# A change to a kernel

A Trainium2 kernel in Tile. Each change is traced through the code before it is run; then its result is given, and at the end why.

## The reference

~~~python
import numpy as np
import jax
import jax.numpy as jnp
def _softmax(x, axis=-1):
    return jax.nn.softmax(x, axis=axis)
def _gelu(x):
    return jax.nn.gelu(x, approximate=True)
def _silu(x):
    return jax.nn.silu(x)
def _sigmoid(x):
    return jax.nn.sigmoid(x)
def _layernorm(x, axis=-1, eps=1e-05):
    m = jnp.mean(x, axis=axis, keepdims=True)
    v = jnp.var(x, axis=axis, keepdims=True)
    return (x - m) / jnp.sqrt(v + eps)
def _scatter_add(tgt, idx, src, axis=0):
    return tgt.at[idx].add(src)
def _segment_sum(src, seg, n):
    return jax.ops.segment_sum(src, seg, n)
kernel_name = 'mk_cond_resid_d2_seqx_r4_6b2098'
def setup_inputs(seed: int=0):
    np.random.seed(seed)
    _w = jnp.asarray
    def _rec_inputs():
        import jax
        import jax.numpy as jnp
        _rk = jax.random.key(seed)
        x = -0.0003929 + 0.9999 * jax.random.normal(jax.random.fold_in(_rk, 1), (128, 64, 256), jnp.float32)
        _lenS = 64 - jax.random.randint(jax.random.fold_in(_rk, 7), (128,), 0, max(1, 64 // 4) + 1, jnp.int32)
        _lenS2 = 64 - jax.random.randint(jax.random.fold_in(_rk, 8), (128,), 0, max(1, 64 // 4) + 1, jnp.int32)
        itok_B_0_2 = jax.random.randint(jax.random.fold_in(_rk, 11), (128,), 0, 3, jnp.int32)
        condB_zX = jax.random.uniform(jax.random.fold_in(_rk, 12), (128,), jnp.float32, 0.0, 0.983423)
        condB_zY = jax.random.uniform(jax.random.fold_in(_rk, 13), (128,), jnp.float32, 0.0, 0.979075)
        condB_zR = jax.random.uniform(jax.random.fold_in(_rk, 14), (128,), jnp.float32, 0.0, 0.9968)
        return (x, itok_B_0_2, condB_zX, condB_zY, condB_zR)
    x, itok_B_0_2, condB_zX, condB_zY, condB_zR = _rec_inputs()
    def _L0_cond_setup():
        import jax, jax.numpy as jnp
        import numpy as np
        B, S, D, F, E = (8, 512, 256, 1024, 5)
        def _dense(x, wi_, wo_):
            return jax.nn.relu(x @ wi_) @ wo_
        key = jax.random.key(seed)
        ks = jax.random.split(key, 9)
        sc = 0.02
        return {'hidden_states': jax.random.normal(ks[0], (B, S, D), jnp.float32), 'type_label': jax.random.randint(ks[1], (B,), 0, E, jnp.int32), 'wi': jax.random.normal(ks[2], (E, D, F), jnp.float32) * sc, 'wo': jax.random.normal(ks[3], (E, F, D), jnp.float32) * sc, 'swi': jax.random.normal(ks[4], (2, D, F), jnp.float32) * sc, 'swo': jax.random.normal(ks[5], (2, F, D), jnp.float32) * sc, 'g1': jax.random.normal(ks[6], (3 * D, D), jnp.float32) * sc, 'g2': jax.random.normal(ks[7], (D, 3), jnp.float32) * sc}
    _L0_cond_all = _L0_cond_setup()
    _L0_cond_in = {k: v for k, v in _L0_cond_all.items() if k in ('wi', 'wo', 'swi', 'swo', 'g1', 'g2')}
    del _L0_cond_all
    def _L1_cond_setup():
        import jax, jax.numpy as jnp
        import numpy as np
        key = jax.random.key(seed)
        k1, k2, k3, k4 = jax.random.split(key, 4)
        B, H, W = (64, 256, 256)
        return {'y': jax.random.uniform(k1, (B, H, W), dtype=jnp.float32), 'zX': jax.random.uniform(k2, (B, 1), dtype=jnp.float32), 'zY': jax.random.uniform(k3, (B, 1), dtype=jnp.float32), 'zR': jax.random.uniform(k4, (B, 1), dtype=jnp.float32), 'dx': 1, 'dy': 1}
    _L1_cond_all = _L1_cond_setup()
    _L1_cond_in = {k: v for k, v in _L1_cond_all.items() if k in ()}
    del _L1_cond_all
    return {'x': x, 'itok_B_0_2': itok_B_0_2, 'condB_zX': condB_zX, 'condB_zY': condB_zY, 'condB_zR': condB_zR, 'L0_cond_wi': _L0_cond_in['wi'], 'L0_cond_wo': _L0_cond_in['wo'], 'L0_cond_swi': _L0_cond_in['swi'], 'L0_cond_swo': _L0_cond_in['swo'], 'L0_cond_g1': _L0_cond_in['g1'], 'L0_cond_g2': _L0_cond_in['g2']}
def reference(x, itok_B_0_2, condB_zX, condB_zY, condB_zR, L0_cond_wi, L0_cond_wo, L0_cond_swi, L0_cond_swo, L0_cond_g1, L0_cond_g2):
    import jax
    import jax.numpy as jnp
    def _L0_cond_ref(hidden_states, type_label, wi, wo, swi, swo, g1, g2):
        import jax, jax.numpy as jnp
        import numpy as np
        B, S, D, F, E = (8, 512, 256, 1024, 5)
        def _dense(x, wi_, wo_):
            return jax.nn.relu(x @ wi_) @ wo_
        x = hidden_states
        s0 = _dense(x, swi[0], swo[0])
        s1 = _dense(x, swi[1], swo[1])
        wi_sel = wi[type_label]
        wo_sel = wo[type_label]
        h = jax.nn.relu(jnp.einsum('bsd,bdf->bsf', x, wi_sel))
        eo = jnp.einsum('bsf,bfd->bsd', h, wo_sel)
        gate_in = jnp.concatenate([eo[:, 0], s0[:, 0], s1[:, 0]], axis=-1)
        w = jax.nn.softmax(jax.nn.relu(gate_in @ g1) @ g2, axis=-1)
        w = w[:, :, None, None]
        return eo * w[:, 0] + s0 * w[:, 1] + s1 * w[:, 2]
    def _L1_cond_ref(y, zX, zY, zR, dx, dy):
        import jax, jax.numpy as jnp
        import numpy as np
        yp_x = jnp.pad(y, ((0, 0), (0, 0), (1, 1)), mode='reflect')
        lap_x = (yp_x[:, :, :-2] - 2.0 * y + yp_x[:, :, 2:]) / (dx * dx)
        yp_y = jnp.pad(y, ((0, 0), (1, 1), (0, 0)), mode='reflect')
        lap_y = (yp_y[:, :-2, :] - 2.0 * y + yp_y[:, 2:, :]) / (dy * dy)
        du_dt = zX[:, :, None] * lap_x + zY[:, :, None] * lap_y + zR[:, :, None] * y * (1.0 - y)
        return du_dt
    x = x + _L0_cond_ref(x, itok_B_0_2, L0_cond_wi, L0_cond_wo, L0_cond_swi, L0_cond_swo, L0_cond_g1, L0_cond_g2)
    x = x + _L1_cond_ref(x, condB_zX[:, None], condB_zY[:, None], condB_zR[:, None], 1, 1)
    return x
_drawn_inputs = setup_inputs
def setup_inputs(seed=0):
    import zlib
    import numpy as np
    out = dict(_drawn_inputs(seed))
    spreads = {}
    factors = {'L0_cond_g1': 8.0, 'L0_cond_g2': 8.0}
    for name, (base, spread) in spreads.items():
        noise = np.random.default_rng([zlib.crc32(name.encode()), seed]).standard_normal(out[name].shape)
        drawn = base * np.exp(spread * noise) if base else spread * noise
        out[name] = jnp.asarray(drawn.astype(out[name].dtype))
    for name, factor in factors.items():
        out[name] = (out[name] * factor).astype(out[name].dtype)
    return out
~~~

## The kernel

This version passes the check below. Parts that the changes do not touch are left out, as marked.

~~~python
from contextlib import ExitStack
import concourse.bass as bass
import concourse.tile as tile
from concourse import mybir
from concourse._compat import with_exitstack
from concourse.masks import make_identity
F32 = mybir.dt.float32
F32R = mybir.dt.float32r
I32 = mybir.dt.int32
AF = mybir.ActivationFunctionType
ALU = mybir.AluOpType
AX = mybir.AxisListType
SP = mybir.EngineType.SP
P = 128
B, S, D, F = 128, 64, 256, 1024
NE = 5
NF = F // P
NQ = NF // 2
NB = 4
NU = B // NB + NE * (NB - 1) // NB
NSLOT = NU * NB
NQUAD = (B // NB - 3 * NE + 3) // 4
NPAIR = (B // NB - NE + 2) // 2
NBIG = NPAIR - 2 * NQUAD
NSURE = B // NB + 1 - 2 * NPAIR
HALF = NBIG - 1
UH = 2 * NPAIR + NSURE - 1
GROUPS = [(2 * NB * g, 2 * NB) for g in range(2 * NQUAD, NPAIR)] + [(u * NB, NB) for u in range(2 * NPAIR, UH)]
GROUPS.insert(HALF, (UH * NB, NB // 2))
NRUN = len(GROUPS)
GROUPS += [(u * NB, NB) for u in range(UH, NU)]
NG = len(GROUPS)
ST = 4
NT = S // ST
NP = NT // 2
N = ST * B
LAG = 2
EI = 100
NWARM = 8
# ... lines 40 to 42 left out
def cond_resid_kernel(ctx: ExitStack, tc: tile.TileContext, xg, xs, xn, itok, z, we, ws, g1, g2, out):
    nc = tc.nc
    const = ctx.enter_context(tc.tile_pool(name="const", bufs=1))
    wpool = ctx.enter_context(tc.tile_pool(name="wpool", bufs=8))
    win = ctx.enter_context(tc.tile_pool(name="win", bufs=2))
    pool4 = ctx.enter_context(tc.tile_pool(name="pool4", bufs=25))
    small = ctx.enter_context(tc.tile_pool(name="small", bufs=16))
    opool = ctx.enter_context(tc.tile_pool(name="opool", bufs=4))
    ppool = ctx.enter_context(tc.tile_pool(name="ppool", bufs=6, space=bass.MemoryType.PSUM))
    pseed = ctx.enter_context(tc.tile_pool(name="pseed", bufs=2, space=bass.MemoryType.PSUM))
    dram = ctx.enter_context(tc.tile_pool(name="dram", bufs=1, space=bass.MemoryType.DRAM))
    eo_d = dram.tile([NSLOT * NT, ST * D], F32, name="eo_d")
    sh_d = dram.tile([4, P, ST * D], F32, name="sh_d")
    wo_d = [dram.tile([P, 2 * 2 * D], F32, name=f"wo_d{i}") for i in range(2 * NQ)]
    wi_d = [dram.tile([P, 2, 7, P], F32, name=f"wi_d{i}") for i in range(2 * NQ)]
    def psum(name):
        return ppool.tile([P, 512], F32, tag="ps", name=name)
    def seeded(name):
        return pseed.tile([P, 512], F32, tag="pb", name=name)
    def slot4(name, dtype=F32R):
        return pool4.tile([P, 2, 512], dtype, tag="t4", name=name)
    def slot2(name, dtype=F32):
        return small.tile([P, 512], dtype, tag="s2", name=name)
    def mm(out_ap, lhsT, rhs, start, stop):
        tc.keep_in_program_order(
            nc.tensor.matmul(out_ap, lhsT=lhsT, rhs=rhs, start=start, stop=stop, skip_group_check=True)
        )
    class Ordered:
        on = False
        def __init__(self, engine):
            self.engine = engine
        def __getattr__(self, name):
            call = getattr(self.engine, name)
            def keep(*args, **kwargs):
                ins = call(*args, **kwargs)
                return tc.keep_in_program_order(ins) if Ordered.on else ins
            return keep
    vec, act, gps = (Ordered(engine) for engine in (nc.vector, nc.scalar, nc.gpsimd))
    def in_order(on):
        Ordered.on = on
    def dma(dst, src):
        tc.keep_in_program_order(nc.sync.dma_start(dst, src))
    def split(dst_hi, dst_lo, src, lo_eng):
        act.activation(dst_hi, src, AF.Copy)
        lo_eng.tensor_tensor(dst_lo, src, dst_hi.bitcast(F32), ALU.subtract)
    wsr, wop, wip = {}, {}, {}
    def load_ws(u, c0=0, c1=512):
        if u not in wsr:
            wsr[u] = slot4(f"wsr{u}", F32)
        e, q = divmod(u, NQ)
        dma(wsr[u][:, :, c0:c1], ws[e, :, 2 * q : 2 * q + 2, c0:c1])
    def slotw(name, shape, dtype):
        return wpool.tile(shape, dtype, tag="wo", name=name)
    def load_raw(u, src):
        wsr[u] = slotw(f"wsr{u}", [P, 2, 512], F32)
        dma(wsr[u], src)
    def split_wo(u):
        wop[u] = slotw(f"wo{u}", [P, 2, 2, D], F32R)
        split(wop[u][:, :, 0, :], wop[u][:, :, 1, :], wsr[u][:, :, 256:512], vec)
    def flat_wo(u):
        return wop[u].rearrange("p a b c -> p (a b c)").bitcast(F32)
    def keep_wo(u):
        dma(wo_d[u], flat_wo(u))
    def load_wo(u):
        wop[u] = slotw(f"wo{u}", [P, 2, 2, D], F32R)
        dma(flat_wo(u), wo_d[u])
    wsum = {}
    def sum_wi(u, eng):
        r = wsr[u]
        s = wsum[u] = slot2(f"wsum{u}")
        s1, s2, s3, s4 = (s[:, i * P : (i + 1) * P] for i in range(4))
        a11, a12, a21, a22 = (r[:, i, j * P : (j + 1) * P] for i in range(2) for j in range(2))
        eng.tensor_tensor(s1, a21, a22, ALU.add)
        eng.tensor_tensor(s2, s1, a11, ALU.subtract)
        eng.tensor_tensor(s3, a11, a21, ALU.subtract)
        eng.tensor_tensor(s4, a12, s2, ALU.subtract)
    def split_wi(u, parts=(0, 1)):
        r = wsr[u]
        if 0 in parts:
            wip[u] = win.tile([P, 2, 7, P], F32R, tag="w", name=f"wi{u}")
        w, a22 = wip[u], r[:, 1, P : 2 * P]
        blocks = ((A11, A22, r[:, 0, 0:256]), (A22, S1, a22)), ((S1, S4 + 1, wsum[u]),)
        for part in parts:
            for b0, b1, src in blocks[part]:
                dst = w[:, :, b0:b1, :].rearrange("p h b c -> p h (b c)")
                split(dst[:, 0, :], dst[:, 1, :], src, vec)
    def keep_wi(u):
        dma(wi_d[u], wip[u].bitcast(F32))
    def load_wi(n, q):
        u = (n % 2) * NQ + q
        w = win.tile([P, 2, 7, P], F32R, tag="w", name=f"wi{n}_{q}")
        dma(w.bitcast(F32), wi_d[u])
        wip[n * NQ + q] = w
    xraw, xop, xsum = {}, {}, {}
    def load_x(p, order=((0, 0), (1, 0), (0, 1), (1, 1))):
        for k, l in order:
            xraw[p, k, l] = slot2(f"xr{p}_{k}{l}")
            dma(xraw[p, k, l], xs[2 * p + l, :, k, :])
    def by_batch(ap):
        return ap.rearrange("p (j s) -> p j s", s=S)
    def sum_x(p, i, eng):
        b11, b12, b21, b22 = (xraw[p, k, l] for k in range(2) for l in range(2))
        like = by_batch if p >= EI else (lambda ap: ap)
        x = xsum[p, i] = slot2(f"xt{p}_{i}")
        a, b = {
            T1: lambda: (b12, b11),
            T2: lambda: (b22, like(xsum[p, T1])),
            T3: lambda: (b22, b12),
            T4: lambda: (b21, like(xsum[p, T2])),
        }[i]()
        eng.tensor_tensor(like(x), a, b, ALU.subtract)
    def split_x(p, i, eng):
        src = {B11: (0, 0), B21: (1, 0), B22: (1, 1)}
        src = xraw[(p,) + src[i]] if i in src else xsum[p, i]
        x = xop[p, i] = slot4(f"x{p}_{i}")
        like = by_batch if p >= EI and i in (B11, B21, B22) else (lambda ap: ap)
        split(like(x[:, 0, :]), like(x[:, 1, :]), src, eng)
    def behind(first, dst, load):
        gps.tensor_copy(dst[..., 0:1], first[..., 0:1])
        load()
    def load_ws_behind(first, u, c0, c1):
        if u not in wsr:
            wsr[u] = slot4(f"wsr{u}", F32)
        behind(first, wsr[u][:, 0, c0:c1], lambda: load_ws(u, c0, c1))
# ... lines 167 to 179 left out
    idle = small.tile([P, 512], mybir.dt.bfloat16, tag="s2", name="idle")
# ... lines 181 to 185 left out
    it_i = const.tile([P, 1], I32, name="it_i")
    nc.gpsimd.dma_start(it_i, itok)
    zt = const.tile([P, 3], F32, name="zt")
    g1t = opool.tile([P, ST + 2, D], F32, tag="yb", name="g1t")
    g2t = const.tile([P, 2, 3], F32, name="g2t")
    ident = const.tile([P, P], F32, name="ident")
    tab = const.tile([1, NSLOT + NU + 1], I32, name="tab")
    gidx = const.tile([P, NT], I32, name="gidx")
    gone = const.tile([P, 1], I32, name="gone")
    def order_batches():
        make_identity(nc, ident)
        tri = const.tile([P, P], F32, name="tri")
# ... lines 198 to 201 left out
        ones = const.tile([P, P], F32, name="ones")
        gps.memset(ones, 1.0)
        tables = slot2("below"), slot2("part")
        below, part = (t[:, 0 : 16 * NE * NE].rearrange("p (a b) -> p a b", b=4 * NE) for t in tables)
# ... lines 206 to 210 left out
        io_i = const.tile([P, NSLOT], I32, name="io_i")
        gps.iota(io_i, pattern=[[1, NSLOT]], base=0, channel_multiplier=0)
        io = const.tile([P, NSLOT], F32, name="io")
        vec.tensor_copy(io, io_i)
        bc_i = const.tile([P, 1], I32, name="bc_i")
        gps.iota(bc_i, pattern=[[0, 1]], base=0, channel_multiplier=1)
        bc = const.tile([P, 1], F32, name="bc")
        vec.tensor_copy(bc, bc_i)
        it = const.tile([P, 1], F32, name="it")
        vec.tensor_copy(it, it_i)
        vec.tensor_scalar(it, it, 0.0, float(NE - 1), ALU.max, ALU.min)
        oh = const.tile([P, NE], F32, name="oh")
# ... lines 223 to 227 left out
        rank = const.tile([P, NE], F32, name="rank")
        vec.tensor_copy(rank, pm[:, 0:NE])
        cnt = const.tile([P, NE], I32, name="cnt")
        vec.tensor_scalar(cnt, pm[:, NE : 2 * NE], float(NB - 1), None, ALU.add)
        cntb = const.tile([P, NE], I32, name="cntb")
        vec.tensor_scalar(cntb, cnt, -NB, None, ALU.bitwise_and)
        size = const.tile([P, 4, NE], F32, name="size")
        upto = const.tile([P, 4, NE], F32, name="upto")
# ... lines 236 to 248 left out
        base = const.tile([P, 4 * NE + 1], F32, name="base")
        vec.memset(base[:, 0:1], 0.0)
        vec.tensor_reduce(base[:, 1:], part, AX.X, ALU.add)
        shift = const.tile([P, 4, NE], F32, name="shift")
# ... lines 253 to 257 left out
        inside = const.tile([P, 3, NE], F32, name="inside")
# ... lines 259 to 263 left out
        slot = const.tile([P, 1], F32, name="slot")
        vec.tensor_reduce(slot, rank, AX.X, ALU.add)
        gf = const.tile([P, NT], F32, name="gf")
        slot16 = const.tile([P, 1], F32, name="slot16")
# ... lines 268 to 271 left out
        own = const.tile([P, NSLOT], F32, name="own")
# ... lines 273 to 276 left out
        ge = [const.tile([1, NU], F32, name=f"ge{i}") for i in range(4)]
        gt = const.tile([1, NU], F32, name="gt")
# ... lines 279 to 298 left out
    def clear_spare():
        zero = pool4.tile([P, ST * D], F32, tag="t4", name="zero")
        gps.memset(zero, 0.0)
        r0, r1 = UH * NB * NT, NSLOT * NT
        for r in range(r0, r1, P):
            n = min(P, r1 - r)
            dma(eo_d[r : r + n, :], zero[:n, :])
    graw, gw, gxr, gx, gval = {}, {}, {}, {}, {}
    spare = {}
    def own(g, key, make):
        if g < NRUN:
            return make()
        if key not in spare:
            spare[key] = make()
        return spare[key]
    def group_tile(g, shape, dtype, name):
        pool, tag = (pool4, "t4") if GROUPS[g][1] > NB else (small, "s2")
        return own(g, name, lambda: pool.tile(shape, dtype, tag=tag, name=f"{name}{g}"))
    def load_batches(s0, n, dst):
        for j0 in range(0, n, NB):
            _, vals = nc.values_load_multi_w_load_instructions(
                tab[0:1, s0 + j0 : s0 + j0 + NB], engines=(SP,), min_val=0, max_val=B - 1,
                skip_runtime_bounds_check_because="the table's entries are bounded on the chip",
            )
            for j in range(min(NB, n)):
                dma(dst(j0 + j), xg[bass.ds(vals[j], 1), :, :].rearrange("o p k -> p (o k)"))
    def load_group_x(g):
        s0, n = GROUPS[g]
        xr = gxr[g] = group_tile(g, [P, n, 2 * S], F32, "gxr")
        load_batches(s0, n, lambda j: xr[:, j, :])
    def expert_of(slot):
        u = slot // NB
        return nc.values_load(
            tab[0:1, NSLOT + u : NSLOT + u + 1], engines=(SP,), min_val=0, max_val=NE - 1,
            skip_runtime_bounds_check_because="the table's entries are bounded on the chip",
        )
    def group_expert(g):
        gval[g] = expert_of(GROUPS[g][0])
    def load_fours(n):
        s0 = (n - EI) * 4 * NB
        gval[n] = expert_of(s0)
        if n == EI:
            load_we(n, 0)
        xr = [opool.tile([P, ST + 2, D], F32, tag="yb", name=f"xr{n}_{l}") for l in range(2)]
        xr = [t.rearrange("p r d -> p (r d)")[:, 0 : 4 * S * NB].rearrange("p (j c) -> p j c", c=2 * S) for t in xr]
        load_batches(s0, 4 * NB, lambda j: xr[j // (2 * NB)][:, j % (2 * NB), :])
        for k in range(2):
            for l in range(2):
                xraw[n, k, l] = xr[l][:, :, k * S : (k + 1) * S]
    def load_we(n, q):
        load_raw(n * NQ + q, we[bass.ds(gval[n], 1), :, 2 * q : 2 * q + 2, :].rearrange("o p f c -> p (o f) c"))
    def load_group_w(g):
        group_expert(g)
        for h in range(NQ):
            r = own(g, ("raw", h), lambda: slot4(f"gwr{g}_{h}", F32))
            dma(r, we[bass.ds(gval[g], 1), :, 2 * h : 2 * h + 2, :].rearrange("o p f c -> p (o f) c"))
            graw[g, 2 * h], graw[g, 2 * h + 1] = r[:, 0, :], r[:, 1, :]
    def load_group(g):
        load_group_w(g)
        load_group_x(g)
    def load_first_group():
        load_group_x(0)
        group_expert(0)
        for f in range(NF):
            graw[0, f] = slot2(f"gwr0_{f}")
            dma(graw[0, f], we[bass.ds(gval[0], 1), :, f, :].rearrange("o p c -> p (o c)"))
    def split_group_x(g):
        hi = group_tile(g, [P, 2, GROUPS[g][1], S], F32R, "gxh")
        lo = group_tile(g, [P, 2, GROUPS[g][1], S], F32R, "gxl")
        src = gxr.pop(g).rearrange("p j (k s) -> p k j s", k=2)
        act.activation(hi, src, AF.Copy)
        gps.tensor_tensor(lo, src, hi.bitcast(F32), ALU.subtract)
        gx[g] = (hi.rearrange("p k j s -> p k (j s)"), lo.rearrange("p k j s -> p k (j s)"))
    def split_group_w(g, f):
        w = own(g, ("w", f), lambda: slot4(f"gw{g}_{f}"))
        split(w[:, 0, :], w[:, 1, :], graw[g, f], vec)
        gw[g, f] = w
    eot, yb, sh = {}, {}, {}
    wgt = const.tile([P, 3], F32, name="wgt")
    cz = const.tile([P, 3], F32, name="cz")
    gate_in = {}
    def gather(dst, src, idx):
        nc.gpsimd.indirect_dma_start(
            out=dst, out_offset=None, in_=src, in_offset=bass.IndirectOffsetOnAxis(ap=idx, axis=0)
        )
    def load_eo(t):
        eot[t] = pool4.tile([P, ST * D], F32, tag="t4", name=f"eo{t}")
        gather(eot[t], eo_d[:, :], gidx[:, t : t + 1])
    def load_y(t):
        yb[t] = opool.tile([P, ST + 2, D], F32, tag="yb", name=f"yb{t}")
        dma(yb[t][:, 2:, :], xn[:, t * ST : (t + 1) * ST, :])
    def load_gate():
        eog = small.tile([P, D], F32, tag="s2", name="eog")
        gather(eog, eo_d.rearrange("r (s d) -> (r s) d", d=D)[:, :], gone)
        gate_in["eo"] = eog
    def load_sh(t):
        for j in range(2):
            sh[t, j] = pool4.tile([P, ST, D], F32, tag="t4", name=f"sh{t}_{j}")
            dma(sh[t, j].rearrange("p s d -> p (s d)"), sh_d[2 * t + j])
    def load_row():
        row = gate_in["row"] = small.tile([P, 2, D], F32, tag="s2", name="row")
        for j in range(2):
            dma(row[:, j, :], sh_d[j, :, 0:D])
    def gate_shared():
        g = gate_in["s"] = small.tile([P, 4, P], F32, tag="s2", name="gis")
        pt = psum("pt_s")
        for i in range(4):
            tc.keep_in_program_order(
                nc.tensor.transpose(
                    pt[:, i * P : (i + 1) * P], gate_in["row"][:, i // 2, (i % 2) * P : (i % 2 + 1) * P], ident
                )
            )
        vec.tensor_copy(g.rearrange("p i c -> p (i c)"), pt)
    def gate_expert():
        g = gate_in["e"] = small.tile([P, 2, P], F32, tag="s2", name="gie")
        pt = psum("pt_e")
        for i in range(2):
            tc.keep_in_program_order(
                nc.tensor.transpose(pt[:, i * P : (i + 1) * P], gate_in["eo"][:, i * P : (i + 1) * P], ident)
            )
        vec.tensor_copy(g.rearrange("p i c -> p (i c)"), pt[:, 0 : 2 * P])
    def gate_hidden(src, blocks, name):
        ph = psum(name)
        for m in range(2):
            for i, block in enumerate(blocks):
                rhs = gate_in[src][:, i, :]
                mm(ph[:, m * P : (m + 1) * P], g1t[:, block, m * P : (m + 1) * P], rhs, i == 0, i == len(blocks) - 1)
        return ph[:, 0 : 2 * P]
    def gate_hidden_s():
        gate_in["hs"] = small.tile([P, 2 * P], F32, tag="s2", name="ghs")
        vec.tensor_copy(gate_in["hs"], gate_hidden("s", range(2, 6), "pgs"))
    def gate_hidden_e():
        gh = gate_in["h"] = small.tile([P, 2, P], F32, tag="s2", name="gh")
        flat = gh.rearrange("p m c -> p (m c)")
        vec.tensor_tensor(flat, gate_hidden("e", range(2), "pge"), gate_in["hs"], ALU.add)
        vec.tensor_scalar(flat, flat, 0.0, None, ALU.max)
    def gate_weights():
# ... lines 436 to 438 left out
        nmx = const.tile([P, 1], F32, name="nmx")
        lg = const.tile([P, 3], F32, name="lg")
# ... lines 441 to 444 left out
        sm = const.tile([P, 1], F32, name="sm")
# ... lines 446 to 448 left out
    def step_factors():
        vec.tensor_add(cz[:, 0:1], zt[:, 0:1], zt[:, 1:2])
        vec.tensor_scalar(cz[:, 0:1], cz[:, 0:1], -2.0, 1.0, ALU.mult, ALU.add)
        vec.tensor_add(cz[:, 0:1], cz[:, 0:1], zt[:, 2:3])
        vec.tensor_scalar(cz[:, 1:2], zt[:, 2:3], -1.0, None, ALU.mult)
        vec.tensor_scalar(cz[:, 2:3], zt[:, 1:2], 2.0, None, ALU.mult)
    def add_y(t, src, j, rows):
        y = yb[t][:, 2 + rows[0] : 2 + rows[-1] + 1, :]
        vec.scalar_tensor_tensor(y, src, wgt[:, j : j + 1], y, ALU.mult, ALU.add)
    def start_y(t, half):
        e = eot[t].rearrange("p (s d) -> p s d", d=D)
        add_y(t, e[:, 2 * half : 2 * half + 2, :], 0, (2 * half, 2 * half + 1))
    def halo(t):
        if t == 0:
            act.activation(yb[0][:, 1:2, :], yb[0][:, 3:4, :], AF.Copy)
        else:
            act.activation(yb[t][:, 0:2, :], yb[t - 1][:, ST : ST + 2, :], AF.Copy)
    dif = {}
    def half_rows(t, half):
        if t == 0:
            return (2, 2) if half == 0 else (4, 1)
        if t == NT - 1:
            return (1, 2) if half == 0 else (3, 1)
        return (1 + 2 * half, 2)
    def edges(dst, c, eng):
        if eng is act:
            act.activation(dst[..., 0 : D : D - 1], c[..., 1 : D - 1 : D - 3], AF.Copy, scale=2.0)
        else:
            eng.tensor_scalar(dst[..., 0 : D : D - 1], c[..., 1 : D - 1 : D - 3], 2.0, None, ALU.mult)
    def diffuse_a(t, half, eng=gps, edge=gps):
        y = yb[t]
        r0, n = half_rows(t, half)
        c = y[:, r0 : r0 + n, :]
        a, b, q = (small.tile([P, 2, D], F32, tag="s2", name=f"l{k}{t}_{r0}") for k in "abq")
        dif[t, half] = a[:, :n, :], b[:, :n, :], q[:, :n, :], c
        act.activation(q[:, :n, :], c, AF.Identity, bias=cz[:, 0:1], scale=cz[:, 1:2])
        eng.tensor_tensor(a[:, :n, 1 : D - 1], c[:, :, 0 : D - 2], c[:, :, 2:D], ALU.add)
        edges(a[:, :n, :], c, edge)
        eng.tensor_tensor(b[:, :n, :], y[:, r0 - 1 : r0 - 1 + n, :], y[:, r0 + 1 : r0 + 1 + n, :], ALU.add)
    def diffuse_b(t, half, step):
        a, b, q, c = dif[t, half]
        if step == 0:
            vec.tensor_mul(q, q, c)
        elif step == 1:
            vec.scalar_tensor_tensor(q, a, zt[:, 0:1], q, ALU.mult, ALU.add)
        else:
            vec.scalar_tensor_tensor(q, b, zt[:, 1:2], q, ALU.mult, ALU.add)
            diffuse_end(t, half)
    def diffuse_end(t, half):
        a, b, q, c = dif.pop((t, half))
        r0, n = half_rows(t, half)
        s0 = ST * t + r0 - 2
        dma(out[:, s0 : s0 + n, :], q)
    ha, hb, accs, late = {}, {}, {}, []
    def tokens(n):
        return n if n >= EI else n // 2
    def product(dst, w, i, x, start, stop):
        for j, (wp, xp) in enumerate(((0, 0), (0, 1), (1, 0))):
            mm(dst, w[:, wp, i, :], x[:, xp, :], start and j == 0, stop and j == 2)
    def hidden(store, key, src):
        h = slot4(f"h{key[0]}_{key[1]}{'ab'[store is hb]}")
        act.activation(h[:, 0, :], src, AF.Relu)
        vec.scalar_tensor_tensor(h[:, 1, :], src, 0.0, h[:, 0, :].bitcast(F32), ALU.max, ALU.subtract)
        store[key] = h
    def run(work):
        for w in work:
            w()
    def finish_late():
        run(late)
        late.clear()
    def unit(n, q, gaps, hooks):
# ... lines 520 to 522 left out
        pa = psum(f"pa{n}_{q}")
        pb = seeded(f"pb{n}_{q}")
        product(pa, w, A11, xop[p, B11], True, False)
        act.activation(pb, pa, AF.Copy)
        finish_late()
        run(gaps[0])
        run(hooks[0])
        product(pb, w, S2, xop[p, T2], False, False)
        product(pa, w, A12, xop[p, B21], False, True)
        u2 = slot2(f"u2_{n}_{q}")
        act.activation(u2, pb, AF.Copy)
        hidden(ha, (n, f), pa)
        run(gaps[1])
        run(hooks[1])
        product(pb, w, S3, xop[p, T3], False, False)
        pd = psum(f"pd{n}_{q}")
        product(pd, w, S1, xop[p, T1], True, False)
        u3 = slot2(f"u3_{n}_{q}")
        act.activation(u3, pb, AF.Copy)
        c22 = slot2(f"c22_{n}_{q}")
        vec.tensor_tensor(c22, pd, u3, ALU.add)
        run(gaps[2])
        run(hooks[2])
        product(pb, w, A22, xop[p, T4], False, True)
        product(pd, w, S4, xop[p, B22], False, True)
        hidden(hb, (n, f + 1), c22)
        hidden(ha, (n, f + 1), pb)
        vec.tensor_tensor(pd, pd, u2, ALU.add)
        late.append(lambda: hidden(hb, (n, f), pd))
        run(hooks[3])
    def plain_weights(u, raw):
        w = slot4(f"wi_plain{u}").rearrange("p h c -> p (h c)").rearrange("p (h f c) -> p h f c", h=2, f=2)
        split(w[:, 0, :, :], w[:, 1, :, :], raw[:, :, 0:256], vec)
        return w
    def plain_tile(n, q, l, w, x, bank, apart=False):
        ps = [bank(f"pu{n}_{q}{l}{f}") for f in range(2)]
        todo = [(k, j, wp, xp) for k in range(2) for j, (wp, xp) in enumerate(((0, 0), (0, 1), (1, 0)))]
        order = [(f, *t) for f in range(2) for t in todo] if apart else [(f, *t) for t in todo for f in range(2)]
        for f, k, j, wp, xp in order:
            mm(ps[f], w[:, wp, f, k * P : (k + 1) * P], x[k][:, xp, :], k + j == 0, k == 1 and j == 2)
        return [lambda f=f: hidden((ha, hb)[l], (n, 2 * q + f), ps[f]) for f in range(2)]
    def plain_units():
        x12 = slot4("x12")
        w = []
        def weights(u):
            w.append(plain_weights(u, wsr[u]))
        def tile(u, l, bank=psum):
            return plain_tile(0, u, l, w[u], (xop[0, B11], xop[0, B21]) if l == 0 else (x12, xop[0, B22]), bank)
        split_x(0, B11, vec)
        weights(0)
# ... lines 573 to 582 left out
        sum_wi(2, gps)
        wide, narrow = tile_a(0, 0)
        run(tile(1, 0))
        run(wide)
# ... lines 587 to 597 left out
    def row_work(n, l, i, fs, wide):
        store = (ha, hb)[l]
        u0 = n * NQ if n >= EI else n % 2 * NQ
        def one(f):
            key = n, l, i
            if key not in accs:
                accs[key] = ppool.tile([P, 2, D], F32, tag="ps", name=f"acc{n}_{l}{i}")
# ... lines 605 to 611 left out
            else:
                mm(accs[key][:, 0, :], h[:, 1, cols], wo[:, 0, :], False, f == NF - 1)
                if f == NF - 1:
                    evacuate(n, l, i)
        return [lambda f=f: one(f) for f in fs]
    def tile_a(n, q):
        fs = (2 * q, 2 * q + 1)
        if n == 2 * NP - 1:
            return [[w for f in fs for i in range(ST) for w in row_work(n, 0, i, (f,), wide)] for wide in (True, False)]
        return [[w for i in range(ST) for w in row_work(n, 0, i, fs, wide)] for wide in (True, False)]
    def tile_b(n, rows, fs=range(NF)):
        return [[w for i in rows for w in row_work(n, 1, i, fs, wide)] for wide in (True, False)]
    def evacuate(n, l, i):
        acc = accs.pop((n, l, i))
        if n >= EI:
            o = small.tile([P, D], F32, tag="s2", name=f"eo{n}_{l}{i}")
            act.activation(o, acc[:, 0, :], AF.Copy)
            vec.tensor_add(o, acc[:, 1, :], o)
            r0 = ((n - EI) * 4 * NB + l * 2 * NB) * S + i * P
            dma(eo_d.rearrange("r (s d) -> (r s) d", d=D)[r0 : r0 + P, :], o)
        elif n < 2:
            if i == 0:
                sh[l, n] = pool4.tile([P, ST, D], F32, tag="t4", name=f"sh{l}_{n}")
# ... lines 635 to 637 left out
            if i == ST - 1:
                dma(sh_d[2 * l + n], sh.pop((l, n)).rearrange("p s d -> p (s d)"))
        else:
            t = n // 2 * 2 + l
            for half in (0,) if n == 2 * NP - 1 else (1, 0):
                add_y(t, acc[:, half, :], 1 + n % 2, (i, i))
    def item(n, before, bg):
        last, first = n == 2 * NP - 1, n == 0
        for q in range(NQ):
            hooks = [bg.get((q, j), []) for j in range(4)]
            if first and q < 2:
                gaps = None
            elif q == 0:
                wide, narrow = before
                gaps = [wide[: len(wide) // 2], wide[len(wide) // 2 :], narrow]
            else:
                wide, narrow = tile_a(n, q - 1)
                gaps = [wide[:5], wide[5:], narrow]
            if first and q == 0:
                plain_units()
            elif last and q == NQ - 1:
                end_unit(n, gaps, hooks)
            elif not first or q > 1:
                unit(n, q, gaps, hooks)
        if last:
            return None
        wide, narrow = tile_a(n, NQ - 1)
        run(row_work(n, 1, 0, range(NF - 2), True))
        finish_late()
        run(wide)
        run(narrow)
        run(bg.get((NQ, 0), []))
        rest = row_work(n, 1, 0, (NF - 2, NF - 1), True)
        w1, _ = tile_b(n, (1,))
        run(rest + w1 + tile_b(n, (0, 1))[1])
        run(bg.get((NQ, 1), []))
        return tile_b(n, (2, 3))
    last_raw, last_op = {}, {}
    def load_last(n):
        q, p = NQ - 1, n // 2
        last_raw["w"] = slot4("w_last", F32)
        dma(last_raw["w"][:, :, 0:256], ws[n % 2, :, 2 * q : 2 * q + 2, 0:256])
        last_raw["x"] = slot2("x_last")
        dma(last_raw["x"], xs[2 * p + 1, :, 0, :])
    def split_last_w(n):
        last_op["w"] = plain_weights("_last", last_raw["w"])
    def split_last_x(n):
        x = last_op["x"] = slot4("x12_last")
        split(x[:, 0, :], x[:, 1, :], last_raw["x"], vec)
    def diagonals():
        d = slot2("diag")
        last_op["d"] = [d[:, i * P : (i + 1) * P] for i in range(3)]
        for dst, f in zip(last_op["d"], (zt[:, 0:1], zt[:, 1:2], cz[:, 2:3])):
            act.activation(dst, ident, AF.Copy, scale=f)
    def end_unit(n, gaps, hooks):
# ... lines 693 to 696 left out
        run(out_a)
        for g in gaps:
            run(g)
        for h in hooks:
            run(h)
        for i in range(ST):
            for wide in (True, False):
                run(row_work(n, 0, i, (2 * q, 2 * q + 1), wide))
        diffuse_a(t - 1, 0, vec, act)
        out_b = plain_tile(n, q, 1, w, (last_op["x"], xop[p, B22]), psum, True)
# ... lines 707 to 726 left out
        qb, qc = (small.tile([P, D], F32, tag="s2", name=f"end_q{k}") for k in "bc")
        lb, lc = (psum(f"lin_{k}")[:, 0:D] for k in "bc")
        def beside(dst, row, stop=False):
            mm(dst[:, 1:D], dx, row[:, 0 : D - 1], False, False)
            mm(dst[:, 0 : D - 1], dx, row[:, 1:D], False, False)
            mm(dst[:, 0 : D : D - 1], dx, row[:, 1 : D - 1 : D - 3], False, stop)
# ... lines 733 to 746 left out
        diffuse_b(t, 1, 2)
        vec.tensor_tensor(qc, lc, qc, ALU.add)
        nc.scalar.dma_start(out[:, S - 1, :], qc)
        vec.tensor_tensor(qb, lb, qb, ALU.add)
        nc.sync.dma_start(out[:, S - 2, :], qb)
    hbuf, gacc, total = {}, {}, []
    def up(g, f):
        w, (xh, xl), cols = gw[g, f], gx[g], GROUPS[g][1] * S
        ps = own(g, ("up", f % 2), lambda: (seeded if f % 2 and cols == 512 else psum)(f"up{g}_{f}"))
        todo = [(k, wp, xx) for k in range(2) for wp, xx in ((0, xh), (0, xl), (1, xh))]
        for i, (k, wp, xx) in enumerate(todo):
            mm(ps[:, :cols], w[:, wp, k * P : (k + 1) * P], xx[:, k, :], i == 0, i == len(todo) - 1)
        hi = own(g, ("h", f), lambda: slot2(f"gh{g}_{f}", F32R))
        lo = slot2(f"gl{g}_{f}", F32R) if cols == 512 else hi[:, 256:512]
        act.activation(hi[:, :cols], ps[:, :cols], AF.Relu)
        vec.scalar_tensor_tensor(
            lo[:, :cols], ps[:, :cols], 0.0, hi[:, :cols].bitcast(F32), ALU.max, ALU.subtract
        )
        hbuf[g, f] = hi, lo
    def down(g, fs):
        w = [gw.pop((g, f)) for f in fs]
        m = GROUPS[g][1] * S // P
        h = [hbuf.pop((g, f)) for f in fs]
        if fs[0] == 0:
            gacc[g] = [
                own(g, ("acc", i), lambda: ppool.tile([P, 2, D], F32, tag="ps", name=f"gacc{g}_{i}")) for i in range(m)
            ]
        for i in range(m):
            for j, f in enumerate(fs):
                mm(gacc[g][i], h[j][0][:, i * P : (i + 1) * P], w[j][:, :, 256:512], f == 0, False)
        for i in range(m):
            for j, f in enumerate(fs):
                mm(gacc[g][i][:, 0, :], h[j][1][:, i * P : (i + 1) * P], w[j][:, 0, 256:512], False, f == NF - 1)
            if fs[-1] == NF - 1 and g != NRUN - 1:
                store_group(g, i)
    def store_group(g, i):
        acc = gacc[g][i]
        o = own(g, ("o", i), lambda: small.tile([P, D], F32, tag="s2", name=f"ge{g}_{i}"))
        act.activation(o, acc[:, 0, :], AF.Copy)
        vec.tensor_add(o, acc[:, 1, :], o)
        r0 = GROUPS[g][0] * S + i * P
        dma(eo_d.rearrange("r (s d) -> (r s) d", d=D)[r0 : r0 + P, :], o)
    def ahead(g, f):
        if g >= NRUN:
            return
        if f == 0:
            if g == NRUN - 3:
                slots = nc.values_load(
                    tab[0:1, NSLOT + NU : NSLOT + NU + 1], min_val=0, max_val=NSLOT,
                    skip_runtime_bounds_check_because="the table's entries are bounded on the chip",
                )
                total.append(slots)
            if g + 1 < NRUN:
                if g <= NBIG and g != HALF:
                    load_group_w(g + 1)
                if g != HALF:
                    load_group_x(g + 1)
            if g < 2:
                reload(g)
            for u in range(3 * g, min(3 * g + 3, 2 * NQ)):
                load_wo(u)
            if g == NRUN - 2:
                load_x(1)
            if g == NRUN - 1:
                load_wi(2, 0)
                load_wi(2, 1)
                load_row()
        if f == 5 and g < 2:
            again(g)
        if g + 1 == HALF and f == 4:
            load_group_x(g + 2)
        if f == 6 and (g + 1 == HALF or NBIG <= g < NRUN - 2):
            load_group_w(g + 2)
        if g == 0 and f + FIRST < NF:
            split_group_w(0, f + FIRST)
        if g == HALF + 1 and f + 6 < NF:
            split_group_w(g, f + 6)
        if g + 1 < NRUN:
            if f == (0 if g == HALF else 4):
                split_group_x(g + 1)
            if g != HALF or f < 6:
                split_group_w(g + 1, f)
        elif f < 7:
            if f < 4:
                sum_x(1, T1 + f, gps)
            split_x(1, (B11, B21, T2, T3, T1, T4, B22)[f], vec)
    def stream(g0, g1):
        steps = [(g, tuple(range(f, f + LAG))) for g in range(g0, g1) for f in range(0, NF, LAG)]
        for i in range(len(steps) + 1):
            if i < len(steps):
                for f in steps[i][1]:
                    ahead(steps[i][0], f)
                    up(steps[i][0], f)
            if i >= 1:
                down(*steps[i - 1])
    def join(*parts):
        bg = {}
        for part in parts:
            for k, v in part.items():
                bg.setdefault(k, []).extend(v)
        return bg
    def at(k, *work):
        return {divmod(k, 4): list(work)}
    FIRST = 4
    def out_parts(u):
        split_wo(u)
        if u < 2 * NQ:
            keep_wo(u)
    def in_parts(u, parts):
        split_wi(u, parts)
        if 1 in parts and u < 2 * NQ:
            keep_wi(u)
    UNITS = list(range(2 * NQ)) + list(range(EI * NQ, (EI + NQUAD) * NQ))
    def load_unit(u):
        if u in wsr:
            return
        if u < 2 * NQ:
            load_ws(u)
        else:
            load_we(*divmod(u, NQ))
    def weights_of(n, first=0):
        parts = []
        for q in range(first, NQ):
            v = UNITS.index(n * NQ + q)
            own, *behind = UNITS[v : v + 4]
            if len(behind) > 0:
                parts.append(at(4 * q, lambda u=behind[0]: in_parts(u, (0,))))
                parts.append(at(4 * q + 1, lambda u=behind[0]: in_parts(u, (1,))))
            parts.append(at(4 * q + 2, lambda u=own: out_parts(u)))
            if len(behind) > 1:
                parts.append(at(4 * q + 3, lambda u=behind[1]: sum_wi(u, vec)))
            if len(behind) > 2:
                parts.append(at(4 * q + 3, lambda u=behind[2]: load_unit(u)))
        return join(*parts)
    def reload(u):
        e, q = divmod(u, NQ)
        load_raw(u, ws[e, :, 2 * q : 2 * q + 2, :])
    def again(u):
        sum_wi(u, gps)
        split_wi(u)
        keep_wi(u)
        wip.pop(u)
    ordering = order_batches()
    def order():
        next(ordering, None)
    bg = join(
        at(8, lambda: split_x(0, T1, vec), lambda: split_x(0, T4, vec), lambda: sum_wi(3, vec), lambda: load_ws(4)),
        weights_of(0, 2),
        at(14, order),
        at(16, order),
        at(17, order),
    )
    left = item(0, ([], []), bg)
    def next_fours(n, sums, splits):
        return join(
            *(at(k, lambda i=i: sum_x(n, i, vec)) for i, k in zip((T1, T2, T3, T4), sums)),
            *(
                at(k, lambda i=i: split_x(n, i, gps if i == B22 else vec))
                for i, k in zip((B11, T2, B21, T3, T1, T4, B22), splits)
            ),
        )
    bg = join(
        weights_of(1),
        at(2, order),
        at(3, lambda: load_fours(EI)),
        at(8, lambda: dma(zt, z)),
        at(11, clear_spare, lambda: dma(g1t, g1), lambda: dma(g2t, g2)),
        next_fours(EI, (10, 12, 14, 15), (15, 16, 16, 16, 16, 17, 17)),
    )
    left = item(1, left, bg)
    for n in range(EI, EI + NQUAD):
        parts = [weights_of(n)]
        if n + 1 < EI + NQUAD:
            parts += [
                at(0, lambda: load_fours(n + 1)),
                next_fours(n + 1, (6, 10, 14, 15), (15, 16, 16, 16, 16, 17, 17)),
            ]
        else:
            parts += [
                at(12, load_first_group),
                at(16, lambda: split_group_x(0), *(lambda f=f: split_group_w(0, f) for f in range(FIRST))),
            ]
        left = item(n, left, join(*parts))
    wide, narrow = left
    run(wide + narrow)
    in_order(False)
    stream(0, NRUN)
    tc.mark_branch_hint_location("seldom", "LikelyTaken", (mybir.EngineType.PE,))
    with tc.If(total[0] > UH * NB, label="seldom"):
        for g in range(NRUN, NG):
            load_group(g)
            split_group_x(g)
            for f in range(NF):
                split_group_w(g, f)
            stream(g, g + 1)
    in_order(True)
    for i in range(len(gacc[NRUN - 1])):
        store_group(NRUN - 1, i)
    def ahead_w(n):
        return {
            (q, 3): [lambda m=n + (q + 2) // NQ, r=(q + 2) % NQ: load_wi(m, r)]
            for q in range(NQ)
            if n * NQ + q + 2 < 2 * NP * NQ - 1
        }
    def next_x(p):
        if p == NP:
            return {}
        if p == 2:
            sums, splits, eng, slow = (8, 9, 10, 11), (12, 15, 14, 16, 16, 17, 16), gps, (B11, B21, B22)
        else:
            sums, splits, eng, slow = (10, 12, 14, 15), (15, 16, 16, 16, 16, 17, 17), vec, (B22,)
        return join(
            at(4, lambda: load_x(p)),
            *(at(k, lambda i=i: sum_x(p, i, eng)) for i, k in zip((T1, T2, T3, T4), sums)),
            *(
                at(k, lambda i=i: split_x(p, i, gps if i in slow else vec))
                for i, k in zip((B11, T2, B21, T3, T1, T4, B22), splits)
            ),
        )
    def diffusion(t, k, with_halo=True, second=3, steps=(0, 1, 2)):
        parts = [at(k, lambda: halo(t))] if with_halo else []
        for half in range(2):
            i = k + second * half
            parts.append(at(i, lambda half=half: diffuse_a(t, half)))
            for step in range(3):
                parts.append(at(i + 2 + steps[step] * half + step * (1 - half), lambda half=half, step=step: diffuse_b(t, half, step)))
        return join(*parts)
    def starts(t, k, apart=1):
        return join(*(at(k + apart * half, lambda half=half: start_y(t, half)) for half in range(2)))
    def sums(t, k):
        work = []
        for j in range(2):
            for half in range(2):
                rows = 2 * half, 2 * half + 1
                work.append(
                    lambda j=j, rows=rows: add_y(t, sh[t, j][:, rows[0] : rows[1] + 1, :], 1 + j, rows)
                )
        work += [lambda half=half: start_y(t, half) for half in range(2)]
        return join(*(at(k + i, w) for i, w in enumerate(work)))
    left = [], []
    for p in range(1, NP):
        ta, tb = 2 * p, 2 * p + 1
        for e in range(2):
            n = 2 * p + e
            parts = [ahead_w(n)]
            if n == 2:
                load_gate()
                parts.append(at(0, gate_shared))
                parts.append(at(1, gate_hidden_s))
                parts.append(at(4, lambda: load_y(0)))
                parts.append(at(5, step_factors))
                parts.append(at(4, gate_expert))
                parts.append(at(6, gate_hidden_e, lambda: load_y(2)))
                parts.append(at(7, lambda: load_sh(0)))
# ... lines 1001 to 1040 left out
def kernel(x, itok_B_0_2, condB_zX, condB_zY, condB_zR, L0_cond_wi, L0_cond_wo, L0_cond_swi, L0_cond_swo, L0_cond_g1, L0_cond_g2):
# ... lines 1042 to 1045 left out
    def weights(wi, wo):
        wi, wo = np.asarray(wi), np.asarray(wo)
        e = wi.shape[0]
        a = wi.reshape(e, 2, P, NF, P).transpose(0, 2, 3, 1, 4).reshape(e, P, NF, 2 * P)
        b = wo.reshape(e, NF, P, D).transpose(0, 2, 1, 3)
        return np.ascontiguousarray(np.concatenate([a, b], axis=-1))
# ... lines 1052 to 1063 left out
    args = [
        nc.dram_tensor(f"{n}_in", a.shape, mybir.dt.from_np(a.dtype), kind="ExternalInput").ap()
        for n, a in arrays.items()
    ]
    args.append(nc.dram_tensor("y_out", (B, S, D), F32, kind="ExternalOutput").ap())
# ... lines 1069 to 1073 left out
~~~

## The check

Each version is built for the chip and then run in the instruction-level simulator with its race detector on. The run must end, and the outputs must be finite and agree with the reference within bounds. A version can fail by a data race, a semaphore race, a deadlock, NaN or inf, wrong values, a read of memory that it has not written, or a refusal by the build. The simulator fills memory that was never written with NaN and refuses most reads of bytes that still belong to an earlier tile. Tile gives a tile its slot at its first write; tiles of one tag take their slots in the order in which the code first writes them, while other ready work may be reordered; a deadlock over slots is found when the kernel is built.

## Change 1, to the kernel above

~~~diff
--- before.py
+++ after.py
@@ -546,8 +546,12 @@
         product(pb, w, A22, xop[p, T4], False, True)
         product(pd, w, S4, xop[p, B22], False, True)
         hidden(hb, (n, f + 1), c22)
-        hidden(ha, (n, f + 1), pb)
-        vec.tensor_tensor(pd, pd, u2, ALU.add)
+        soon = n < 2 or n >= EI
+        for is_sum in (soon, not soon):
+            if is_sum:
+                vec.tensor_tensor(pd, pd, u2, ALU.add)
+            else:
+                hidden(ha, (n, f + 1), pb)
         late.append(lambda: hidden(hb, (n, f), pd))
         run(hooks[3])
     def plain_weights(u, raw):
@@ -771,14 +775,18 @@
             gacc[g] = [
                 own(g, ("acc", i), lambda: ppool.tile([P, 2, D], F32, tag="ps", name=f"gacc{g}_{i}")) for i in range(m)
             ]
-        for i in range(m):
+        def wide(i):
             for j, f in enumerate(fs):
                 mm(gacc[g][i], h[j][0][:, i * P : (i + 1) * P], w[j][:, :, 256:512], f == 0, False)
-        for i in range(m):
+        def narrow(i):
             for j, f in enumerate(fs):
                 mm(gacc[g][i][:, 0, :], h[j][1][:, i * P : (i + 1) * P], w[j][:, 0, 256:512], False, f == NF - 1)
-            if fs[-1] == NF - 1 and g != NRUN - 1:
+            if fs[-1] == NF - 1:
                 store_group(g, i)
+        work = [lambda i=i, part=part: part(i) for part in (wide, narrow) for i in range(m)]
+        if (g, fs[-1]) == (NRUN - 1, NF - 1):
+            return work
+        run(work)
     def store_group(g, i):
         acc = gacc[g][i]
         o = own(g, ("o", i), lambda: small.tile([P, D], F32, tag="s2", name=f"ge{g}_{i}"))
@@ -819,12 +827,12 @@
             load_group_w(g + 2)
         if g == 0 and f + FIRST < NF:
             split_group_w(0, f + FIRST)
-        if g == HALF + 1 and f + 6 < NF:
-            split_group_w(g, f + 6)
+        if g == HALF + 1 and f + 4 < NF:
+            split_group_w(g, f + 4)
         if g + 1 < NRUN:
             if f == (0 if g == HALF else 4):
                 split_group_x(g + 1)
-            if g != HALF or f < 6:
+            if g != HALF or f < 4:
                 split_group_w(g + 1, f)
         elif f < 7:
             if f < 4:
@@ -834,11 +842,13 @@
         steps = [(g, tuple(range(f, f + LAG))) for g in range(g0, g1) for f in range(0, NF, LAG)]
         for i in range(len(steps) + 1):
             if i < len(steps):
+                in_order(steps[i][0] == HALF)
                 for f in steps[i][1]:
                     ahead(steps[i][0], f)
                     up(steps[i][0], f)
             if i >= 1:
-                down(*steps[i - 1])
+                rest = down(*steps[i - 1])
+        return rest
     def join(*parts):
         bg = {}
         for part in parts:
@@ -911,7 +921,7 @@
         at(3, lambda: load_fours(EI)),
         at(8, lambda: dma(zt, z)),
         at(11, clear_spare, lambda: dma(g1t, g1), lambda: dma(g2t, g2)),
-        next_fours(EI, (10, 12, 14, 15), (15, 16, 16, 16, 16, 17, 17)),
+        next_fours(EI, (10, 12, 14, 16), (16, 16, 16, 16, 16, 17, 17)),
     )
     left = item(1, left, bg)
     for n in range(EI, EI + NQUAD):
@@ -919,7 +929,7 @@
         if n + 1 < EI + NQUAD:
             parts += [
                 at(0, lambda: load_fours(n + 1)),
-                next_fours(n + 1, (6, 10, 14, 15), (15, 16, 16, 16, 16, 17, 17)),
+                next_fours(n + 1, (6, 10, 14, 16), (16, 16, 16, 16, 16, 17, 17)),
             ]
         else:
             parts += [
@@ -930,7 +940,7 @@
     wide, narrow = left
     run(wide + narrow)
     in_order(False)
-    stream(0, NRUN)
+    rest = stream(0, NRUN)
     tc.mark_branch_hint_location("seldom", "LikelyTaken", (mybir.EngineType.PE,))
     with tc.If(total[0] > UH * NB, label="seldom"):
         for g in range(NRUN, NG):
@@ -940,8 +950,6 @@
                 split_group_w(g, f)
             stream(g, g + 1)
     in_order(True)
-    for i in range(len(gacc[NRUN - 1])):
-        store_group(NRUN - 1, i)
     def ahead_w(n):
         return {
             (q, 3): [lambda m=n + (q + 2) // NQ, r=(q + 2) % NQ: load_wi(m, r)]
@@ -983,7 +991,7 @@
                 )
         work += [lambda half=half: start_y(t, half) for half in range(2)]
         return join(*(at(k + i, w) for i, w in enumerate(work)))
-    left = [], []
+    left = rest, []
     for p in range(1, NP):
         ta, tb = 2 * p, 2 * p + 1
         for e in range(2):
~~~

### Trace

1. Hunks in order.
 - unit: for n < 2 or n >= EI, the DVE add `pd += u2` is written before `hidden(ha, (n, f + 1), pb)`. This touches PSUM pd and pb and one t4 tile.
 - down: wide and narrow become closures; for (g, last f) = (NRUN - 1, NF - 1) the list is returned, not run. The `g != NRUN - 1` exception on `store_group` goes.
 - ahead: the split of the group after HALF moves from 6 ahead to 4 ahead (t4 tiles).
 - stream: `in_order` is on only for HALF, and the last `down` result is returned.
 - next_fours, twice: sum T4 moves from 15 to 16, and split B11 from 15 to 16 (s2, t4).
 - Top level: `rest = stream(0, NRUN)`; the loop of `store_group(NRUN - 1, i)` after the If is removed; `left = rest, []`.

2. Constants. NU = 32 + 3 = 35, NSLOT = 140, NQUAD = 20 // 4 = 5, NPAIR = 29 // 2 = 14, NBIG = 4, NSURE = 5, HALF = 3, UH = 32. GROUPS: 0..2 are (80,8), (88,8), (96,8); 3 is (128,2); 4 is (104,8); 5..8 are (112,4), (116,4), (120,4), (124,4). So NRUN = 9. Groups 9..11 are (128,4), (132,4), (136,4). The last ordinary group is 8, with slots 124..127 and m = 4*64/128 = 2.

3. unit. The add reads pd and u2; hidden reads pb. Neither reads what the other writes, and the late `hidden(hb, (n, f), pd)` still follows the add. u2 was copied from pb before the final product into pb. The swap changes DVE order only; values are the same.

4. Splits around HALF. At g = 3, f = 0..3 split gw[4,0..3]. At g = 4, f = 0..3 split gw[4,4..7] through `split_group_w(g, f + 4)`. `up(4, 4)` comes after `ahead(4, 0)`, which wrote gw[4,4]. Raw tiles for group 4 are loaded at g = 2, f = 6. Can t4 overflow? Before `down(4, (0, 1))` is written, gw4 has 8 tiles, gw5 has 4, the x halves 2, and at most 8 raws are live, about 22 of 25. Closed by that count.

5. in_order and the return value. Within g = 3 the vector, scalar and gpsimd work keeps the written order, which follows each producer. `rest` is always bound, because the last i is at least 1. For groups 9..11 `down` runs its work and returns None, which is ignored. After the If, `in_order(True)` restores the state.

6. next_fours. T4 needs T2, summed at 12 (or 10); its sum at 16 is joined ahead of the splits, and T4's split is at 17. B11 reads only xraw, which stays loaded. Producers come first.

7. Does holding group 8 over the If block starve a pool? Across the If stay: gacc[8] (2 ps), gw[8,6] and gw[8,7] (2 t4), and hi for f = 6 and 7 (2 s2, lo sharing hi since cols = 256). Spare groups take 2 acc and 2 up banks: 6 of 6, as with the earlier evacuation after the If. In t4 there are 4 raws, 8 weights, 2 held and 7 x operands: 21 of 25. In s2 there are 3 x tiles, 8 h, 2 o, 2 held and `row`: 16 of 16. The x raws and sums of p = 1 are finished by `f < 7`. It fits, with no room left over in s2.

8. Where the deferred list runs. In item(2, left, ...), q = 0, `wide` has 4 entries, so gaps = [wide(0), wide(1)], [narrow(0), narrow(1)], []. `unit` runs gaps[0] after its first product and gaps[1] after `hidden(ha, (n, f), pa)`. The narrow closures hold `fs[-1] == NF - 1`, so `store_group(8, 0)` and `store_group(8, 1)` are written there. Accumulation into gacc[8] continues in its own two banks; the start flag belonged to f = 0, so nothing clears those bits in between.

9. Who reads those eo_d rows, and when? The stores write rows r0 = 124*64 + i*128, that is, the rows of slots 124..127. Removing the loop after `in_order(True)` removed the only earlier writer. The next reader: in the n == 2 branch, `load_gate()` is called directly while `parts` is being built, not wrapped in a hook. It executes `gather(eog, eo_d.rearrange(...)[:, :], gone)`. The call of item lies in omitted lines, but it needs `parts`, so it comes after.

10. Could dependency tracking put the store before that gather? It follows written order: gather first, store later makes the store wait for the gather (write after read). The gather therefore reads before the store on every schedule, and there is no race to report.

11. Could those rows hold something already? `clear_spare` starts at r0 = UH*NB*NT, which is slot 128; slots 124..127 are not zeroed. Groups 0..7 write 80..123 and 128..129; the fours write 0..79; the spare groups write from 128 on. Nothing else writes 124..127 before the gather.

12. Does any batch sit in 124..127? Experts' counts are rounded up to multiples of 4, so at least 32 units of four are occupied, and unit 31 is slots 124..127. The fill of each unit is in the partly omitted order_batches. A unit made by rounding a count up has at least one real batch, so `gone` for that batch points into the unwritten rows, provided the slots are packed from 0, as `total[0] > UH * NB` implies.

13. Consequence. That partition of eog holds the NaN fill. `gate_expert` transposes `gate_in["eo"]` through the PE against ident, and the NaN goes on through g1t to the gate weights. Later `load_eo` reads come after the stores and are sound; the gate is not.

14. Weighing. The unit swap, split shift, sums and pool counts close. The late store behind the `load_gate` gather is met on every schedule. Nothing is out of bounds and the orderings are tracked, so the build and race detector should have nothing to object to. The bytes read are the NaN fill of DRAM; this is also a read of unwritten memory, but it is expected to appear as NaN in eog or at the transpose. Forecast: failure by NaN.

Verdict before the run: it produces NaN or inf (chance of passing: 4 in 100).

### Result

The version produced NaN or inf.

~~~text
NonfiniteError: eo_d_81 has 768 nan elements, 2.34375% of the runs that the gather moves
~~~

## Trying a fix

Steps 9 to 13 found it: the 768 NaN elements of `eo_d_81` are three of the gather's 128 rows of 256, or 2.34375%. The direct `load_gate()` must follow both deferred `store_group` calls; hook 1 of unit 0 runs just after `gaps[1]`, preserving the deferral.

~~~diff
--- before.py
+++ after.py
@@ -999,7 +999,6 @@
             parts = [ahead_w(n)]
             if n == 2:
-                load_gate()
                 parts.append(at(0, gate_shared))
-                parts.append(at(1, gate_hidden_s))
+                parts.append(at(1, load_gate, gate_hidden_s))
                 parts.append(at(4, lambda: load_y(0)))
                 parts.append(at(5, step_factors))
~~~

`gaps[1]` writes both stores before hook 1 writes the gather, so the gather waits for them; `gate_expert` at 4 still follows it. The new risk is s2 order: `eog` now comes after `gis`, `u2` and the two `o` tiles. Those, `row`, `ghs`, `eog` and two held hidden tiles stay below 16. A direct `load_eo` in left-out lines could be a second fault, but the later reads are likely hooked. Chance of passing: 87 in 100.

The patched version passed the check.

The pass confirms that the gather, placed after `gaps[1]`, meets stored rows, and that the later first write of `eog` brings no slot deadlock; the patched version was not run on a chip. The patch cures the fault: the gather needs both stores, and the deferral stays. The first write of `eog` also falls behind those of `gis` and `u2`, an order that the gather's data does not need. The change's other hunks were not tested alone.

## Why change 1 failed

Tile keeps the written order of accesses that depend on each other. It makes a gather wait for stores written before it, and makes a store written later wait for the gather; it does not move a producer forward. Before the change, the loop of `store_group(NRUN - 1, i)` stood after the If and ahead of the loop over `p`, so a direct `load_gate()` was sound; the change left both stores to be written behind that call. A chip would be harmed: the gather would fetch stale DRAM as gate inputs (not run).

The trace in hindsight. The forecast was right. Steps 8 to 11 decided it, and they hold. Step 12 leaned on left-out lines of `order_batches` for real batches in unit 31; the result bears that out, with three batches pointing there. Step 13's path of the NaN through the transpose and `g1t` was not seen, since the message stops at the source of the gather, and not in `eog` or at the transpose, where step 14 expected the NaN to appear. The patched version passed with the deferral kept, which agrees with the closing of the slot counts in step 7.

To carry over. When a change defers work into a list that a later call runs, find every reader of what that work stores and check that it is written after the list is run, including calls made directly while hooks are being collected.
